# Full raw-Bass kernel for a two-stage residual GNN: edge setup, four gather and segment-sum phases, two normalisation passes

A Trainium2 kernel in raw Bass, reviewed for correctness before it was run.

## The reference

~~~python
import numpy as np
import jax
import jax.numpy as jnp
def _softmax(x, axis=-1):
    return jax.nn.softmax(x, axis=axis)
def _gelu(x):
    return jax.nn.gelu(x, approximate=True)
def _silu(x):
    return jax.nn.silu(x)
def _sigmoid(x):
    return jax.nn.sigmoid(x)
def _layernorm(x, axis=-1, eps=1e-05):
    m = jnp.mean(x, axis=axis, keepdims=True)
    v = jnp.var(x, axis=axis, keepdims=True)
    return (x - m) / jnp.sqrt(v + eps)
def _scatter_add(tgt, idx, src, axis=0):
    return tgt.at[idx].add(src)
def _segment_sum(src, seg, n):
    return jax.ops.segment_sum(src, seg, n)
kernel_name = 'mk_gnn_resnorm_d2_gnn_r8_aae140'
def setup_inputs(seed: int=0):
    np.random.seed(seed)
    _w = jnp.asarray
    def _rec_inputs():
        import jax
        import jax.numpy as jnp
        _gk = jax.random.key(seed)
        x = -0.0001655 + 1 * jax.random.normal(jax.random.fold_in(_gk, 1), (70839, 64), jnp.float32)
        src = jax.random.randint(jax.random.fold_in(_gk, 2), (141678,), 0, 70839, jnp.int32)
        dst = jnp.minimum((70839 * jax.random.uniform(jax.random.fold_in(_gk, 3), (141678,)) ** 2.0).astype(jnp.int32), 70838)
        _o = jnp.argsort(dst, stable=True)
        src = src[_o]
        dst = dst[_o]
        edge_attr_16 = -5.3897e-05 + 0.999841 * jax.random.normal(jax.random.fold_in(_gk, 12), (141678, 16), jnp.float32)
        edge_weight = jax.random.uniform(jax.random.fold_in(_gk, 14), (141678,), jnp.float32, 0.0, 1)
        return (x, src, dst, edge_attr_16, edge_weight)
    x, src, dst, edge_attr_16, edge_weight = _rec_inputs()
    def _L0_gnn_setup():
        import jax, jax.numpy as jnp
        import numpy as np
        N_NODES = 70839
        N_EDGES = 250000
        EMB_DIM = 64
        EPS = 1e-12
        key = jax.random.key(seed)
        k1, k2, k3, k4 = jax.random.split(key, 4)
        ego_embedding = jax.random.normal(k1, (N_NODES, EMB_DIM), dtype=jnp.float32)
        edge_weight = jax.random.uniform(k2, (N_EDGES,), dtype=jnp.float32)
        edge_src = jax.random.randint(k3, (N_EDGES,), 0, N_NODES, dtype=jnp.int32)
        edge_dst = jax.random.randint(k4, (N_EDGES,), 0, N_NODES, dtype=jnp.int32)
        return {'ego_embedding': ego_embedding, 'edge_weight': edge_weight, 'edge_src': edge_src, 'edge_dst': edge_dst}
    _L0_gnn_all = _L0_gnn_setup()
    _L0_gnn_in = {k: v for k, v in _L0_gnn_all.items() if k in ()}
    del _L0_gnn_all
    def _L1_gnn_setup():
        import jax, jax.numpy as jnp
        import numpy as np
        N, E, D, ED, H, O = (12500, 200000, 64, 16, 64, 64)
        key = jax.random.key(seed)
        ks = jax.random.split(key, 8)
        fan_in = 2 * D + ED
        s = 1.0 / np.sqrt(fan_in)
        return {'x': jax.random.normal(ks[0], (N, D), dtype=jnp.float32), 'edge_attr': jax.random.normal(ks[1], (E, ED), dtype=jnp.float32), 'edge_index': jax.random.randint(ks[2], (2, E), 0, N, dtype=jnp.int32), 'W1': jax.random.normal(ks[3], (fan_in, H), dtype=jnp.float32) * s, 'b1': jnp.zeros((H,), dtype=jnp.float32), 'W2': jax.random.normal(ks[4], (2 * H + ED, H), dtype=jnp.float32) * s, 'b2': jnp.zeros((H,), dtype=jnp.float32), 'W3': jax.random.normal(ks[5], (2 * H + ED, O), dtype=jnp.float32) * s, 'b3': jnp.zeros((O,), dtype=jnp.float32)}
    _L1_gnn_all = _L1_gnn_setup()
    _L1_gnn_in = {k: v for k, v in _L1_gnn_all.items() if k in ('W1', 'b1', 'W2', 'b2', 'W3', 'b3')}
    del _L1_gnn_all
    return {'x': x, 'src': src, 'dst': dst, 'edge_attr_16': edge_attr_16, 'edge_weight': edge_weight, 'L1_gnn_W1': _L1_gnn_in['W1'], 'L1_gnn_b1': _L1_gnn_in['b1'], 'L1_gnn_W2': _L1_gnn_in['W2'], 'L1_gnn_b2': _L1_gnn_in['b2'], 'L1_gnn_W3': _L1_gnn_in['W3'], 'L1_gnn_b3': _L1_gnn_in['b3']}
def reference(x, src, dst, edge_attr_16, edge_weight, L1_gnn_W1, L1_gnn_b1, L1_gnn_W2, L1_gnn_b2, L1_gnn_W3, L1_gnn_b3):
    import jax
    import jax.numpy as jnp
    def _L0_gnn_ref(ego_embedding, edge_weight, edge_src, edge_dst):
        import jax, jax.numpy as jnp
        import numpy as np
        N_NODES = 70839
        N_EDGES = 250000
        EMB_DIM = 64
        EPS = 1e-12
        m = ego_embedding[edge_src] * edge_weight[:, None]
        h = jax.ops.segment_sum(m, edge_dst, num_segments=N_NODES)
        norm = jnp.linalg.norm(h, axis=1, keepdims=True)
        return h / jnp.maximum(norm, EPS)
    def _L1_gnn_ref(x, edge_attr, edge_index, W1, b1, W2, b2, W3, b3):
        import jax, jax.numpy as jnp
        import numpy as np
        N, E, D, ED, H, O = (12500, 200000, 64, 16, 64, 64)
        src = edge_index[0]
        dst = edge_index[1]
        n_nodes = x.shape[0]
        def conv(h, W, b):
            m = jnp.concatenate([h[dst], h[src], edge_attr], axis=1) @ W + b
            return jax.ops.segment_sum(m, dst, num_segments=n_nodes)
        h = jax.nn.relu(conv(x, W1, b1))
        h = jax.nn.relu(conv(h, W2, b2))
        return conv(h, W3, b3)
    edge_index = jnp.stack([src, dst])
    x = _layernorm(x + _L0_gnn_ref(x, edge_weight, src, dst), axis=-1)
    x = _layernorm(x + _L1_gnn_ref(x, edge_attr_16, edge_index, L1_gnn_W1, L1_gnn_b1, L1_gnn_W2, L1_gnn_b2, L1_gnn_W3, L1_gnn_b3), axis=-1)
    return x
_drawn_inputs = setup_inputs
def setup_inputs(seed=0):
    import zlib
    import numpy as np
    out = dict(_drawn_inputs(seed))
    spreads = {'L1_gnn_b1': (0.0, 0.1), 'L1_gnn_b2': (0.0, 0.1), 'L1_gnn_b3': (0.0, 0.1)}
    factors = {}
    for name, (base, spread) in spreads.items():
        noise = np.random.default_rng([zlib.crc32(name.encode()), seed]).standard_normal(out[name].shape)
        drawn = base * np.exp(spread * noise) if base else spread * noise
        out[name] = jnp.asarray(drawn.astype(out[name].dtype))
    for name, factor in factors.items():
        out[name] = (out[name] * factor).astype(out[name].dtype)
    return out
~~~

## The kernel

A first version; none has passed the check yet.

The kernel turns each segment sum over sorted destinations into one-hot matmuls that accumulate per 128-node tile in four rotating PSUM banks. It uses linearity to apply the dense weights once per node tile: neighbour sums meet `w_src`, while degree-scaled own features, edge-attribute sums and degree meet `w_self`. The first phase also stores the attribute sums and degrees for the three convolutions. Node arrays between phases live in DRAM scratch padded to whole tiles, and every engine runs its own loop paced by counting semaphores.

~~~python
from contextlib import ExitStack
import concourse.bass as bass
from concourse import mybir
def gnn_residual_layernorm_kernel(nc, x, src, dst, edge_attr, edge_weight, convs, out):
    fp32 = mybir.dt.float32
    i32 = mybir.dt.int32
    ALU = mybir.AluOpType
    ACT = mybir.ActivationFunctionType
    AX = mybir.AxisListType
    ds = bass.ds
    P = 128
    N, D = x.shape
    E, ED = edge_attr.shape
    AD = ED + 1
    SELF = D + AD
    G = 8
    T_REAL = -(-E // P)
    NG = -(-T_REAL // G)
    T = NG * G
    CH = -(-T // P)
    K = -(-N // P)
    NP = K * P
    SHIFT = P.bit_length() - 1
    OH = 4
    NACC = 4
    SC = 8
    NSELF = 2 * SC
    EPS_NORM, EPS_LN = 1e-12, 1e-5
    norm_in = nc.dram_tensor("norm_in", [NP, D], fp32).ap()
    x1 = nc.dram_tensor("x1", [NP, D], fp32).ap()
    h1 = nc.dram_tensor("h1", [NP, D], fp32).ap()
    h2 = nc.dram_tensor("h2", [NP, D], fp32).ap()
    def tiles(ap):
        return ap.rearrange("(k p) d -> p k d", p=P)
    with ExitStack() as ctx:
        def sb(name, shape, dt=fp32):
            return ctx.enter_context(nc.sbuf_tensor(name, shape, dt))
        def sem(name):
            return ctx.enter_context(nc.semaphore(name))
        ident = sb("ident", [P, P])
        zeros = sb("zeros", [P, P])
        iota_i = sb("iota_i", [P, P], i32)
        iota = sb("iota", [P, P])
        base_i = sb("base_i", [P, K], i32)
        negbase = sb("negbase", [P, K])
        src_idx = sb("src_idx", [P, CH * P], i32)
        dst_f = sb("dst_f", [P, CH * P])
        ew = sb("ew", [P, CH * P])
        kh = sb("kh", [P, 1 + CH * P], i32)
        node_sums = sb("node_sums", [P, K, AD])
        weights = [(sb(f"w_src{n}", [D, D]), sb(f"w_self{n}", [SELF, D])) for n in range(len(convs))]
        psum = ctx.enter_context(nc.psum_tensor("psum", [P, 8, 512], fp32))
        setup(nc, locals())
        gather_phase(nc, locals(), "l0", x, norm_in, None, relu=False)
        norm_pass(nc, locals(), "n0", norm_in, x, x1, first=True)
        gather_phase(nc, locals(), "c1", x1, h1, weights[0], relu=True)
        gather_phase(nc, locals(), "c2", h1, h2, weights[1], relu=True)
        gather_phase(nc, locals(), "c3", h2, norm_in, weights[2], relu=False)
        norm_pass(nc, locals(), "n1", norm_in, x1, out, first=False)
class Names:
    def __init__(self, d):
        self.__dict__.update(d)
def setup(nc, env):
    v = Names(env)
    P, G, D, ED, CH, K, E = v.P, v.G, v.D, v.ED, v.CH, v.K, v.E
    fp32, i32, ALU = v.fp32, v.i32, v.ALU
    full = (CH - 1) * P
    rest_rows = E // P - full
    tail = E - (full + rest_rows) * P
    with ExitStack() as ctx:
        def sb(name, shape, dt=fp32):
            return ctx.enter_context(nc.sbuf_tensor(name, shape, dt))
        def sem(name):
            return ctx.enter_context(nc.semaphore(name))
        raw = {"dst": sb("dst_raw", [P, CH, P], i32), "src": sb("src_raw", [P, CH, P], i32),
               "ew": sb("ew_raw", [P, CH, P])}
        raw_f = {"dst": sb("dst_rawf", [P, CH, P]), "src": sb("src_rawf", [P, CH, P]), "ew": raw["ew"]}
        dst_i = sb("dst_i", [P, CH * P], i32)
        given = {"dst": v.dst, "src": v.src, "ew": v.edge_weight}
        padded, loaded, w_loaded = sem("padded"), {n: sem(f"loaded_{n}") for n in raw}, sem("w_loaded")
        consts, ident_ready, as_float = sem("consts"), sem("ident_ready"), sem("as_float")
        turned, taken, dst_int, shifted = sem("turned"), sem("taken"), sem("dst_int"), sem("shifted")
        block = ctx.enter_context(nc.Block())
        order = ["dst", "src", "ew"]
        loads_each = (full > 0) + (rest_rows > 0) + (tail > 0)
        @block.sync
        def _(sync):
            sync.wait_ge(padded, 3)
            for n in order:
                flat = given[n]
                if full:
                    sync.dma_start(raw[n][:, 0:CH - 1, :],
                                   flat[0:full * P].rearrange("(c p e) -> p c e", p=P, e=P)).then_inc(loaded[n], 16)
                if rest_rows:
                    sync.dma_start(raw[n][0:rest_rows, CH - 1, :],
                                   flat[full * P:(full + rest_rows) * P].rearrange("(p e) -> p e", e=P)).then_inc(loaded[n], 16)
                if tail:
                    sync.dma_start(raw[n][rest_rows:rest_rows + 1, CH - 1, 0:tail],
                                   flat[E - tail:E].rearrange("(p e) -> p e", p=1)).then_inc(loaded[n], 16)
            n_loads = 0
            for (w, b), (w_src, w_self) in zip(v.convs, v.weights):
                sync.dma_start(w_self[0:D, :], w[0:D, :]).then_inc(w_loaded, 16)
                sync.dma_start(w_src[:, :], w[D:2 * D, :]).then_inc(w_loaded, 16)
                sync.dma_start(w_self[D:D + ED, :], w[2 * D:2 * D + ED, :]).then_inc(w_loaded, 16)
                sync.dma_start(w_self[D + ED:D + ED + 1, :], b.rearrange("(a d) -> a d", a=1)).then_inc(w_loaded, 16)
                n_loads += 4
            sync.wait_ge(w_loaded, 16 * n_loads)
        @block.gpsimd
        def _(pool):
            pool.memset(raw["dst"][:, CH - 1, :], -1).then_inc(padded, 1)
            pool.memset(raw["src"][:, CH - 1, :], 0).then_inc(padded, 1)
            pool.memset(raw["ew"][:, CH - 1, :], 0.0).then_inc(padded, 1)
            pool.memset(v.ident[:, :], 0.0).then_inc(ident_ready, 1)
            pool.wait_ge(ident_ready, 1)
            pool.affine_select(out=v.ident[:, :], in_=v.ident[:, :], compare_op=ALU.not_equal, fill=1.0,
                               base=0, pattern=[[-1, P]], channel_multiplier=1).then_inc(ident_ready, 1)
            pool.iota(v.iota_i[:, :], pattern=[[1, P]], base=0, channel_multiplier=0).then_inc(consts, 1)
            pool.iota(v.base_i[:, :], pattern=[[-P, K]], base=0, channel_multiplier=0).then_inc(consts, 1)
            pool.memset(v.zeros[:, :], 0.0).then_inc(consts, 1)
        @block.tensor
        def _(pe):
            pe.wait_ge(ident_ready, 2)
            for i, n in enumerate(order):
                pe.wait_ge(as_float, i + 1)
                if i:
                    pe.wait_ge(taken, i)
                for c in range(CH):
                    last = nc.tensor.transpose(v.psum[:, c // 4, (c % 4) * P:(c % 4 + 1) * P],
                                               raw_f[n][:, c, :], v.ident[:, :])
                last.then_inc(turned, 1)
        @block.vector
        def _(dve):
            dve.wait_ge(consts, 3)
            nc.vector.tensor_copy(v.iota[:, :], v.iota_i[:, :])
            nc.vector.tensor_copy(v.negbase[:, :], v.base_i[:, :])
            banks = v.psum[:, 0:-(-CH // 4), :].rearrange("p b c -> p (b c)")[:, 0:CH * P]
            for i, n in enumerate(order):
                dve.wait_ge(loaded[n], 16 * loads_each)
                if n == "ew":
                    nc.vector.tensor_copy(v.zeros[0:1, 0:1], v.zeros[0:1, 0:1]).then_inc(as_float, 1)
                else:
                    nc.vector.tensor_copy(raw_f[n][:, :, :], raw[n][:, :, :]).then_inc(as_float, 1)
                dve.wait_ge(turned, i + 1)
                if n == "dst":
                    nc.vector.tensor_copy(v.dst_f[:, :], banks)
                    nc.vector.tensor_copy(dst_i[:, :], banks).then_inc(taken, 1)
                    dve.wait_ge(taken, 1)
                    nc.vector.tensor_scalar(v.kh[:, 1:1 + CH * P], dst_i[:, :], v.SHIFT, None,
                                            ALU.arith_shift_right).then_inc(shifted, 1)
                    dve.wait_ge(shifted, 1)
                    nc.vector.memset(v.kh[:, 0:1], 0)
                    nc.vector.memset(v.kh[:, v.T_REAL:1 + CH * P], K - 1)
                elif n == "src":
                    nc.vector.tensor_copy(v.src_idx[:, :], banks).then_inc(taken, 1)
                else:
                    nc.vector.tensor_copy(v.ew[:, :], banks).then_inc(taken, 1)
    nc.all_engine_barrier()
def gather_phase(nc, env, name, table, result, weights, relu):
    v = Names(env)
    P, G, D, ED, AD, SELF, K, NG = v.P, v.G, v.D, v.ED, v.AD, v.SELF, v.K, v.NG
    OH, NACC, SC, NSELF = v.OH, v.NACC, v.SC, v.NSELF
    fp32, i32, ALU, ACT, ds = v.fp32, v.i32, v.ALU, v.ACT, v.ds
    first = weights is None
    result_t, table_t = v.tiles(result), None if first else v.tiles(table)
    PAIRS = NG // 2
    ODD = NG % 2
    with ExitStack() as ctx:
        def sb(n, shape, dt=fp32):
            return ctx.enter_context(nc.sbuf_tensor(f"{name}_{n}", shape, dt))
        def sem(n):
            return ctx.enter_context(nc.semaphore(f"{name}_{n}"))
        rows = sb("rows", [P, 2, G, D])
        idx = sb("idx", [P, 2, G], i32)
        onehot = sb("onehot", [P, OH, P])
        sums_t = sb("sums_t", [D, P])
        side_t = sb("side_t", [SELF, P])
        result_sb = sb("result_sb", [P, 2, D])
        if first:
            attr = sb("attr", [P, 2, G, AD])
            weighted = sb("weighted", [P, OH, P])
        else:
            own = sb("own", [P, NSELF, D])
            side = sb("side", [P, SELF])
        acc = v.psum[:, 0:NACC, :]
        dense_ps = v.psum[:, NACC:NACC + 2, :]
        scrap = v.psum[0:1, 7, 0:1]
        idx_ready = sem("idx_ready")
        gathered = [sem("gathered0"), sem("gathered1")]
        attr_loaded = [sem("attr_loaded0"), sem("attr_loaded1")]
        attr_one = sem("attr_one")
        group_used = sem("group_used")
        onehot_free = sem("onehot_free")
        onehot_made = sem("onehot_made")
        onehot_ready = sem("onehot_ready")
        opened = sem("opened")
        evacuated = sem("evacuated")
        dense_done = sem("dense_done")
        result_taken = sem("result_taken")
        stored = [sem("stored0"), sem("stored1")]
        own_loaded, own_ready, side_ready = sem("own_loaded"), sem("own_ready"), sem("side_ready")
        block = ctx.enter_context(nc.Block())
        @block.gpsimd
        def _(pool):
            if first:
                pool.memset(attr[:, :, :, :], 1.0).then_inc(attr_one, 1)
            def gather_group(i, half):
                g = 2 * i + half
                pool.wait_ge(group_used, g + 1)
                pool.tensor_copy(idx[:, half, :], v.src_idx[:, ds(g * G, G)]).then_inc(idx_ready, 1)
                pool.wait_ge(idx_ready, g + 1)
                pool.wait_ge(group_used, 1)
                for j in range(G):
                    pool.indirect_dma_start(rows[:, half, j, :], None, table[:, :],
                                            bass.IndirectOffsetOnAxis(ap=idx[:, half, j:j + 1], axis=0)
                                            ).then_inc(gathered[half], 16)
            with pool.Fori(0, PAIRS) as i:
                gather_group(i, 0)
                gather_group(i, 1)
            if ODD:
                gather_group(PAIRS, 0)
        @block.sync
        def _(sync):
            if first:
                def load_attr(i, half, n_tiles=G, n_edges=None):
                    g = 2 * i + half
                    sync.wait_ge(group_used, g + 1)
                    n = n_tiles if n_edges is None else n_edges // P
                    if n:
                        sync.dma_start(attr[:, half, 0:n, 0:ED],
                                       v.edge_attr[ds(g * G * P, n * P), :].rearrange("(j p) d -> p j d", p=P)
                                       ).then_inc(attr_loaded[half], 16)
                    if n_edges is not None and n_edges % P:
                        sync.dma_start(attr[0:n_edges % P, half, n, 0:ED],
                                       v.edge_attr[v.E - n_edges % P:v.E, :]).then_inc(attr_loaded[half], 16)
                sync.wait_ge(attr_one, 1)
                whole = v.E // (G * P)
                with sync.Fori(0, whole // 2) as i:
                    load_attr(i, 0)
                    load_attr(i, 1)
                if whole % 2:
                    load_attr(whole // 2, 0)
                if v.E % (G * P):
                    load_attr(whole // 2, whole % 2, 0, v.E % (G * P))
            else:
                def load_own(c, n, half):
                    sync.dma_start(own[:, half * SC:half * SC + n, :], table_t[:, ds(c * SC, n), :]
                                   ).then_inc(own_loaded, 16)
                    sync.wait_ge(own_loaded, 16 * (c + 1))
                    sync.sem_inc(own_ready, n)
                def reload_own(c, n, half):
                    sync.wait_ge(side_ready, (c - 1) * SC)
                    load_own(c, n, half)
                chunks = K // SC
                load_own(0, SC, 0)
                load_own(1, SC, 1)
                with sync.Fori(1, chunks // 2) as i:
                    reload_own(2 * i, SC, 0)
                    reload_own(2 * i + 1, SC, 1)
                if chunks % 2:
                    reload_own(chunks - 1, SC, 0)
                if K % SC:
                    reload_own(chunks, K % SC, chunks % 2)
        @block.vector
        def _(dve):
            def make_onehot(t, k):
                s = t + k
                dve.wait_ge(onehot_free, s + 1)
                made = nc.vector.tensor_scalar(onehot[:, ds(s % OH, 1), :].rearrange("p a n -> p (a n)"), v.iota[:, :],
                                               v.dst_f[:, ds(t, 1)], v.negbase[:, ds(k, 1)],
                                               ALU.subtract, ALU.is_equal)
                if first:
                    made.then_inc(onehot_made, 1)
                    dve.wait_ge(onehot_made, s + 1)
                    nc.vector.tensor_scalar(weighted[:, ds(s % OH, 1), :].rearrange("p a n -> p (a n)"),
                                            onehot[:, ds(s % OH, 1), :].rearrange("p a n -> p (a n)"),
                                            v.ew[:, ds(t, 1)], None, ALU.mult).then_inc(onehot_ready, 1)
                else:
                    made.then_inc(onehot_ready, 1)
            def make_side(k):
                if first:
                    return
                dve.wait_ge(own_ready, k + 1)
                dve.wait_ge(opened, k)
                nc.vector.tensor_scalar(side[:, 0:D], own[:, ds(k % NSELF, 1), :].rearrange("p a d -> p (a d)"),
                                        v.node_sums[:, ds(k, 1), ED:AD].rearrange("p a d -> p (a d)"), None, ALU.mult)
                nc.vector.tensor_copy(side[:, D:SELF],
                                      v.node_sums[:, ds(k, 1), :].rearrange("p a d -> p (a d)")).then_inc(side_ready, 1)
            make_side(0)
            with dve.Fori(0, v.T) as t:
                k_first = dve.value_load(v.kh[P - 1:P, ds(t, 1)], min_val=0, max_val=K - 1)
                k_last = dve.value_load(v.kh[P - 1:P, ds(t + 1, 1)], min_val=0, max_val=K - 1)
                make_onehot(t, k_first)
                with dve.If(k_last > k_first):
                    with dve.Fori(k_first + 1, k_last + 1) as k:
                        make_side(k)
                        make_onehot(t, k)
        @block.tensor
        def _(pe):
            def slot(k):
                return ds(k % NACC, 1)
            def add_pair(t, k, half, j):
                s = t + k
                pe.wait_ge(onehot_ready, s + 1)
                if first:
                    nc.tensor.matmul(acc[0:D, slot(k), 0:P], rows[:, half, j, :], weighted[:, ds(s % OH, 1), :],
                                     start=False, stop=True, skip_group_check=True)
                    nc.tensor.matmul(acc[0:AD, slot(k), P:2 * P], attr[:, half, j, :], onehot[:, ds(s % OH, 1), :],
                                     start=False, stop=True, skip_group_check=True).then_inc(onehot_free, 1)
                else:
                    nc.tensor.matmul(acc[0:D, slot(k), 0:P], rows[:, half, j, :], onehot[:, ds(s % OH, 1), :],
                                     start=False, stop=True, skip_group_check=True).then_inc(onehot_free, 1)
            def open_tile(k):
                pe.wait_ge(evacuated, k + 1)
                if first:
                    nc.tensor.matmul(acc[0:D, slot(k), 0:P], v.zeros[:, 0:D], v.zeros[:, :],
                                     start=True, stop=True, skip_group_check=True).then_inc(opened, 1)
                else:
                    pe.wait_ge(side_ready, k + 1)
                    nc.tensor.matmul(acc[0:SELF, slot(k), P:2 * P], side[:, :], v.ident[:, :],
                                     start=True, stop=True, skip_group_check=True).then_inc(opened, 1)
            def dense(k):
                pe.wait_ge(evacuated, NACC + k + 1)
                pe.wait_ge(result_taken, k + 1)
                out_k = dense_ps[:, ds(k % 2, 1), 0:D]
                if first:
                    nc.tensor.matmul(out_k, sums_t[:, :], v.ident[0:D, 0:D], start=True, stop=True,
                                     skip_group_check=True)
                    nc.tensor.matmul(dense_ps[:, ds(k % 2, 1), D:SELF], side_t[0:AD, :], v.ident[0:AD, 0:AD],
                                     start=True, stop=True, skip_group_check=True).then_inc(dense_done, 1)
                else:
                    nc.tensor.matmul(out_k, sums_t[:, :], weights[0][:, :], start=True, stop=False,
                                     skip_group_check=True)
                    nc.tensor.matmul(out_k, side_t[:, :], weights[1][:, :], start=False, stop=True,
                                     skip_group_check=True).then_inc(dense_done, 1)
            def group(i, half):
                g = 2 * i + half
                pe.wait_ge(gathered[half], 16 * G * (i + 1))
                if first:
                    pe.wait_ge(attr_loaded[half], attr_count(i, half))
                for j in range(G):
                    t = g * G + j
                    k_first = pe.value_load(v.kh[P - 1:P, ds(t, 1)], min_val=0, max_val=K - 1)
                    k_last = pe.value_load(v.kh[P - 1:P, ds(t + 1, 1)], min_val=0, max_val=K - 1)
                    add_pair(t, k_first, half, j)
                    with pe.If(k_last > k_first):
                        with pe.Fori(k_first + 1, k_last + 1) as k:
                            open_tile(k)
                            add_pair(t, k, half, j)
                            dense(k - 1)
                nc.tensor.matmul(scrap, v.zeros[:, 0:1], v.zeros[:, 0:1], start=True, stop=True
                                 ).then_inc(group_used, 1)
            def attr_count(i, half):
                return 16 * (i + 1)
            pe.sem_inc(group_used, 2)
            pe.sem_inc(onehot_free, OH)
            open_tile(0)
            with pe.Fori(0, PAIRS) as i:
                group(i, 0)
                group(i, 1)
            if ODD:
                if first and v.E % (G * P) > P and v.E % P:
                    pe.wait_ge(attr_loaded[0], 16 * (PAIRS + 2))
                group(PAIRS, 0)
            nc.tensor.matmul(scrap, v.zeros[:, 0:1], v.zeros[:, 0:1], start=True, stop=True).then_inc(opened, 1)
            dense(K - 1)
        @block.scalar
        def _(act):
            def evacuate(k):
                act.wait_ge(opened, k + 2)
                act.wait_ge(dense_done, k)
                side_rows = AD if first else SELF
                nc.scalar.activation(sums_t[:, :], acc[0:D, ds(k % NACC, 1), 0:P].rearrange("p a n -> p (a n)"), ACT.Copy)
                nc.scalar.activation(side_t[0:side_rows, :],
                                     acc[0:side_rows, ds(k % NACC, 1), P:2 * P].rearrange("p a n -> p (a n)"), ACT.Copy
                                     ).then_inc(evacuated, 1)
            def finish(k, i, b):
                act.wait_ge(dense_done, k + 1)
                act.wait_ge(stored[b], 16 * i)
                if first:
                    nc.scalar.activation(v.node_sums[:, ds(k, 1), :].rearrange("p a d -> p (a d)"), dense_ps[:, b, D:SELF], ACT.Copy)
                nc.scalar.activation(result_sb[:, b, :], dense_ps[:, b, 0:D], ACT.Relu if relu else ACT.Copy
                                     ).then_inc(result_taken, 1)
                act.wait_ge(result_taken, 2 + k + 1)
                act.dma_start(result_t[:, ds(k, 1), :], result_sb[:, b:b + 1, :]).then_inc(stored[b], 16)
            act.preload_act_table(ACT.Relu)
            act.sem_inc(evacuated, NACC)
            act.sem_inc(result_taken, 2)
            evacuate(0)
            with act.Fori(0, (K - 1) // 2) as i:
                evacuate(2 * i + 1)
                finish(2 * i, i, 0)
                evacuate(2 * i + 2)
                finish(2 * i + 1, i, 1)
            for k in range(2 * ((K - 1) // 2), K):
                if k + 1 < K:
                    evacuate(k + 1)
                finish(k, k // 2, k % 2)
            act.wait_ge(stored[0], 16 * -(-K // 2))
            act.wait_ge(stored[1], 16 * (K // 2))
    nc.all_engine_barrier()
def norm_pass(nc, env, name, summed, residual, result, first):
    v = Names(env)
    P, N, D = v.P, v.N, v.D
    fp32, ALU, ACT, AX = v.fp32, v.ALU, v.ACT, v.AX
    per = N // P
    rest = N - per * P
    C = max(c for c in range(1, 80) if per % c == 0)
    steps = [(n * C, C, P) for n in range(per // C)] + ([(None, 1, rest)] if rest else [])
    def view(ap, step):
        at, c, parts = step
        if at is None:
            return ap[per * P:N, :].rearrange("(p c) d -> p c d", c=1)
        return ap[0:per * P, :].rearrange("(p c) d -> p c d", p=P)[:, at:at + c, :]
    with ExitStack() as ctx:
        def sb(n, shape, dt=fp32):
            return ctx.enter_context(nc.sbuf_tensor(f"{name}_{n}", shape, dt))
        def sem(n):
            return ctx.enter_context(nc.semaphore(f"{name}_{n}"))
        a = sb("a", [P, 2, C, D])
        b = sb("b", [P, 2, C, D])
        sq = sb("sq", [P, C, D])
        small = sb("small", [P, 8, C])
        eps = sb("eps", [P, 1])
        loaded = [sem("loaded0"), sem("loaded1")]
        stored = [sem("stored0"), sem("stored1")]
        squared, rooted, chain, reduced, done = sem("squared"), sem("rooted"), sem("chain"), sem("reduced"), sem("done")
        block = ctx.enter_context(nc.Block())
        SQ = 2 if first else 1
        @block.sync
        def _(sync):
            for n, step in enumerate(steps):
                _, c, parts = step
                if n >= 2:
                    sync.wait_ge(stored[n % 2], 16 * (n // 2))
                sync.dma_start(a[0:parts, n % 2, 0:c, :], view(summed, step)).then_inc(loaded[n % 2], 16)
                sync.dma_start(b[0:parts, n % 2, 0:c, :], view(residual, step)).then_inc(loaded[n % 2], 16)
        @block.scalar
        def _(act):
            for n, (_, c, parts) in enumerate(steps):
                h = a[0:parts, n % 2, 0:c, :]
                if first:
                    act.wait_ge(loaded[n % 2], 32 * (n // 2 + 1))
                    act.wait_ge(reduced, SQ * n)
                    nc.scalar.activation(sq[0:parts, 0:c, :], h, ACT.Square).then_inc(squared, 1)
                    act.wait_ge(reduced, SQ * n + 1)
                    nc.scalar.activation(small[0:parts, 1, 0:c], small[0:parts, 0, 0:c], ACT.Sqrt).then_inc(rooted, 1)
                act.wait_ge(chain, n + 1)
                nc.scalar.activation(sq[0:parts, 0:c, :], h, ACT.Square).then_inc(squared, 1)
                act.wait_ge(reduced, SQ * (n + 1))
                nc.scalar.activation(small[0:parts, 5, 0:c], small[0:parts, 4, 0:c], ACT.Sqrt,
                                     bias=eps[0:parts, :], scale=1.0 / D).then_inc(rooted, 1)
                act.wait_ge(done, n + 1)
                act.dma_start(view(result, steps[n]), h).then_inc(stored[n % 2], 16)
            act.wait_ge(stored[0], 16 * -(-len(steps) // 2))
            act.wait_ge(stored[1], 16 * (len(steps) // 2))
        step_sem = sem("step")
        @block.vector
        def _(dve):
            count = [0]
            def link(instruction):
                count[0] += 1
                instruction.then_inc(step_sem, 1)
                dve.wait_ge(step_sem, count[0])
            link(nc.vector.memset(eps[:, :], v.EPS_LN))
            for n, (_, c, parts) in enumerate(steps):
                h, r = a[0:parts, n % 2, 0:c, :], b[0:parts, n % 2, 0:c, :]
                s = sq[0:parts, 0:c, :]
                def col(i):
                    return small[0:parts, i, 0:c]
                def wide(i):
                    return small[0:parts, i, 0:c].rearrange("p (c a) -> p c a", a=1).to_broadcast([parts, c, D])
                dve.wait_ge(loaded[n % 2], 32 * (n // 2 + 1))
                if first:
                    dve.wait_ge(squared, SQ * n + 1)
                    nc.vector.reduce_sum(col(0), s, axis=AX.X).then_inc(reduced, 1)
                    dve.wait_ge(rooted, SQ * n + 1)
                    link(nc.vector.tensor_scalar(col(2), col(1), v.EPS_NORM, None, ALU.max))
                    link(nc.vector.reciprocal(col(2), col(2)))
                    link(nc.vector.tensor_tensor(h, h, wide(2), ALU.mult))
                link(nc.vector.tensor_tensor(h, h, r, ALU.add))
                link(nc.vector.reduce_sum(col(3), h, axis=AX.X))
                link(nc.vector.tensor_scalar(col(3), col(3), 1.0 / D, None, ALU.mult))
                nc.vector.tensor_tensor(h, h, wide(3), ALU.subtract).then_inc(chain, 1)
                dve.wait_ge(squared, SQ * (n + 1))
                nc.vector.reduce_sum(col(4), s, axis=AX.X).then_inc(reduced, 1)
                dve.wait_ge(rooted, SQ * (n + 1))
                link(nc.vector.reciprocal(col(6), col(5)))
                nc.vector.tensor_tensor(h, h, wide(6), ALU.mult).then_inc(done, 1)
    nc.all_engine_barrier()
def kernel(**inputs):
    import numpy as np
    import concourse.bacc as bacc
    from concourse.bass_utils import run_bass_kernel_spmd
    nc = bacc.Bacc("TRN2", target_bir_lowering=False, num_devices=1)
    arrays, args = {}, {}
    for name, value in inputs.items():
        a = np.ascontiguousarray(value)
        arrays[f"in_{name}"] = a
        args[name] = nc.dram_tensor(f"in_{name}", a.shape, mybir.dt.from_np(a.dtype), kind="ExternalInput").ap()
    shape = inputs["x"].shape
    out = nc.dram_tensor("out", shape, mybir.dt.float32, kind="ExternalOutput").ap()
    convs = [(args[f"L1_gnn_W{n}"], args[f"L1_gnn_b{n}"]) for n in (1, 2, 3)]
    gnn_residual_layernorm_kernel(nc, args["x"], args["src"], args["dst"], args["edge_attr_16"],
                                  args["edge_weight"], convs, out)
    r = run_bass_kernel_spmd(nc, [arrays], core_ids=[0])
    return r.results[0]["out"]
~~~

## The check

The check is the build for the chip, then a run in the instruction-level simulator with its race detector on. The run must end, and the outputs must be finite and agree with the reference within bounds. The ways it can end:

A. it passes
B. a data race: two accesses to the same memory (SBUF, PSUM or DRAM) that nothing orders, a PSUM bank conflict among them
C. a semaphore race: a wait that different increments can meet, or an increment or clear that is not ordered with a wait and can change what the wait sees
D. deadlock or hang: instructions wait on each other for ever, whether the build finds the cycle, the simulator stops, or the run times out
E. NaN or inf turns up in an output or on the way
F. wrong values: finite, but they differ from the reference by more than the check allows
G. a read of memory that was never written or still holds another tile's data, or an access out of bounds
H. the build refuses the kernel: no space, an operand or instruction that the hardware rules do not allow, or a check of the builder such as low-precision accumulation
I. the chip stops the program with an error

## The review, before the run

Sizes: E=141678, T_REAL=1107, NG=139, T=1112, CH=9, N=70839, K=554, NP=70912. Hence PAIRS=69 and ODD=1. The last node tile starts at row 70784 and holds 55 real rows.

**Least trusted: the padding rows of `x1`.** `x1` is allocated as `[NP, D]` scratch. Its only writer is the first `norm_pass`. With per=553, C=79 and rest=55, that pass writes seven steps covering rows 0..70783, then `ap[per * P:N, :]`, rows 70784..70838. Nothing writes rows 70839..70911.

Phase c1 reads them. `reload_own(chunks, K % SC, chunks % 2)` is `reload_own(69, 2, 1)`. It loads `table_t[:, ds(c * SC, n), :]`, tiles 552 and 553 over all 128 partitions. Partitions 55..127 of tile 553 are the 73 unwritten rows, which the simulator fills with NaN.

A zero degree does not mask them. `make_side(553)` multiplies `own` by `node_sums[..., ED:AD]`, and NaN times 0 is NaN. `open_tile(553)` then contracts `side` with `ident` over the partitions, so each output column sums NaN times 0 from those partitions. All 128 columns of the first 64 rows of the transposed block become NaN. `dense(553)` carries this to all 128 rows of h1 tile 553, including the 55 real nodes. Later phases and the final normalisation keep it in `out`.

The other tables do not start this fault. `x` is only gathered by valid indices. `h1` and `h2` are stored as whole tiles by `finish`.

**Setup: safe.**
- `padded` reaches 3 before the loads. Each `loaded[n]` gets 3×16 and is awaited in full.
- Padding dst is -1, and n+1 never equals -128k, so its one-hot is zero. Padding src gathers row 0.
- `kh[:, 1107:]` is set to 553, overriding the shifted -1 on partition 127.
- Nine transposes fill the 1152 PSUM columns that are read. `taken` protects their reuse.

**Gather counts: safe.**
- s=t+k runs over 0..1664 without gaps on both DVE and PE. `onehot_free` starts at 4, so pair s waits for pair s-4.
- `group_used` starts at 2, giving correct double buffering of `rows`, `idx` and `attr`. Each group waits for the full `16 * G * (i + 1)`.
- Attributes: 69 loads per half, then two partial loads of 256 and 110 edges. `attr_loaded[0]` ends at 16*71, matching `16 * (PAIRS + 2)`. Stale attribute rows are finite and meet zero one-hots.
- `opened` ends at 555, which `evacuate(553)` needs. `evacuated` starts at 4 and `result_taken` at 2, matching four accumulator banks and two dense banks.
- ACT evacuates k+1 before finishing k. Of ACT's work, PE's `dense(k)` needs only `evacuate(k)` and `finish(k-2)`, so there is no cycle.
- `own` chunk c waits for `side_ready >= (c-1)*8`, so chunk c-2 is consumed before it is overwritten.

**PSUM: safe.** `open_tile` uses `start=True`, which clears the written-bits of the bank in its quadrants. The `start=False` adds overwrite where the bits are clear and accumulate where they are set, consistent with the Trainium skill's PSUM page. ACT reads tile k only after tile k+1 is opened, when PE is in other banks.

**Norm passes: safe.** Two loads per half are awaited as 32. `stored` guards reuse of `a` and `b`. `chain`, `squared`, `reduced` and `rooted` order the shared `sq` and `small`, and `link` orders dependent DVE operations. A zero norm gives 0 times 1e12, which is 0.

**Algebra and space: safe.** The `w_self` rows (dst, attr, bias) match `side` (degree·h, attribute sums, degree). SBUF peaks near 170 KiB per partition.

**Residual doubts.** `step_sem` is created after the Block. Matmul operands also carry an extra unit dimension that the builder must accept. The NaN might be reported as an uninitialised read instead of a non-finite value.

Chances: A 5%, B 4%, C 4%, D 3%, E 57%, F 3%, G 18%, H 5%, I 1%.

Forecast: E

## The result

The version produced NaN or inf.

~~~text
NonfiniteError: x1 has 4672 nan elements, 28.515625%
~~~

## The repair

A later version passed the same check. Against the failing version:

~~~diff
--- before.py
+++ after.py
@@ -77,6 +77,7 @@
         raw_f = {"dst": sb("dst_rawf", [P, CH, P]), "src": sb("src_rawf", [P, CH, P]), "ew": raw["ew"]}
         dst_i = sb("dst_i", [P, CH * P], i32)
         given = {"dst": v.dst, "src": v.src, "ew": v.edge_weight}
+        x1_padded = sem("x1_padded")
         padded, loaded, w_loaded = sem("padded"), {n: sem(f"loaded_{n}") for n in raw}, sem("w_loaded")
         consts, ident_ready, as_float = sem("consts"), sem("ident_ready"), sem("as_float")
         turned, taken, dst_int, shifted = sem("turned"), sem("taken"), sem("dst_int"), sem("shifted")
@@ -105,6 +106,10 @@
                 sync.dma_start(w_self[D + ED:D + ED + 1, :], b.rearrange("(a d) -> a d", a=1)).then_inc(w_loaded, 16)
                 n_loads += 4
             sync.wait_ge(w_loaded, 16 * n_loads)
+            if v.NP > v.N:
+                sync.wait_ge(consts, 3)
+                sync.dma_start(v.x1[v.N:v.NP, :], v.zeros[0:v.NP - v.N, 0:D]).then_inc(x1_padded, 16)
+                sync.wait_ge(x1_padded, 16)
         @block.gpsimd
         def _(pool):
             pool.memset(raw["dst"][:, CH - 1, :], -1).then_inc(padded, 1)
@@ -137,7 +142,7 @@
             for i, n in enumerate(order):
                 dve.wait_ge(loaded[n], 16 * loads_each)
                 if n == "ew":
-                    nc.vector.tensor_copy(v.zeros[0:1, 0:1], v.zeros[0:1, 0:1]).then_inc(as_float, 1)
+                    dve.sem_inc(as_float, 1)
                 else:
                     nc.vector.tensor_copy(raw_f[n][:, :, :], raw[n][:, :, :]).then_inc(as_float, 1)
                 dve.wait_ge(turned, i + 1)
@@ -162,15 +167,15 @@
     fp32, i32, ALU, ACT, ds = v.fp32, v.i32, v.ALU, v.ACT, v.ds
     first = weights is None
     result_t, table_t = v.tiles(result), None if first else v.tiles(table)
-    PAIRS = NG // 2
-    ODD = NG % 2
+    PAIRS = (NG - 1) // 2
+    LAST = range(2 * PAIRS, NG)
     with ExitStack() as ctx:
         def sb(n, shape, dt=fp32):
             return ctx.enter_context(nc.sbuf_tensor(f"{name}_{n}", shape, dt))
         def sem(n):
             return ctx.enter_context(nc.semaphore(f"{name}_{n}"))
         rows = sb("rows", [P, 2, G, D])
-        idx = sb("idx", [P, 2, G], i32)
+        idx = sb("idx", [P, 4, G], i32)
         onehot = sb("onehot", [P, OH, P])
         sums_t = sb("sums_t", [D, P])
         side_t = sb("side_t", [SELF, P])
@@ -187,7 +192,8 @@
         idx_ready = sem("idx_ready")
         gathered = [sem("gathered0"), sem("gathered1")]
         attr_loaded = [sem("attr_loaded0"), sem("attr_loaded1")]
-        attr_one = sem("attr_one")
+        last_attr_loaded, attr_one = sem("last_attr_loaded"), sem("attr_one")
+        n_last = v.E - (NG - 1) * G * P
         group_used = sem("group_used")
         onehot_free = sem("onehot_free")
         onehot_made = sem("onehot_made")
@@ -203,44 +209,50 @@
         def _(pool):
             if first:
                 pool.memset(attr[:, :, :, :], 1.0).then_inc(attr_one, 1)
-            def gather_group(i, half):
-                g = 2 * i + half
+            def copy_indices(g, slot):
+                pool.tensor_copy(idx[:, slot, :], v.src_idx[:, ds(g * G, G)]).then_inc(idx_ready, 1)
+            def gather_group(i, quarter, last=False):
+                g = 4 * i + quarter
                 pool.wait_ge(group_used, g + 1)
-                pool.tensor_copy(idx[:, half, :], v.src_idx[:, ds(g * G, G)]).then_inc(idx_ready, 1)
                 pool.wait_ge(idx_ready, g + 1)
-                pool.wait_ge(group_used, 1)
+                if not last:
+                    copy_indices(g + 1, (quarter + 1) % 4)
                 for j in range(G):
-                    pool.indirect_dma_start(rows[:, half, j, :], None, table[:, :],
-                                            bass.IndirectOffsetOnAxis(ap=idx[:, half, j:j + 1], axis=0)
-                                            ).then_inc(gathered[half], 16)
-            with pool.Fori(0, PAIRS) as i:
-                gather_group(i, 0)
-                gather_group(i, 1)
-            if ODD:
-                gather_group(PAIRS, 0)
+                    pool.indirect_dma_start(rows[:, quarter % 2, j, :], None, table[:, :],
+                                            bass.IndirectOffsetOnAxis(ap=idx[:, quarter, j:j + 1], axis=0)
+                                            ).then_inc(gathered[quarter % 2], 16)
+            copy_indices(0, 0)
+            quads = (NG - 1) // 4
+            if quads:
+                with pool.Fori(0, quads) as i:
+                    for quarter in range(4):
+                        gather_group(i, quarter)
+            for g in range(4 * quads, NG):
+                gather_group(g // 4, g % 4, last=g == NG - 1)
         @block.sync
         def _(sync):
             if first:
-                def load_attr(i, half, n_tiles=G, n_edges=None):
+                def load_attr(i, half):
                     g = 2 * i + half
                     sync.wait_ge(group_used, g + 1)
-                    n = n_tiles if n_edges is None else n_edges // P
-                    if n:
-                        sync.dma_start(attr[:, half, 0:n, 0:ED],
-                                       v.edge_attr[ds(g * G * P, n * P), :].rearrange("(j p) d -> p j d", p=P)
-                                       ).then_inc(attr_loaded[half], 16)
-                    if n_edges is not None and n_edges % P:
-                        sync.dma_start(attr[0:n_edges % P, half, n, 0:ED],
-                                       v.edge_attr[v.E - n_edges % P:v.E, :]).then_inc(attr_loaded[half], 16)
+                    sync.dma_start(attr[:, half, :, 0:ED],
+                                   v.edge_attr[ds(g * G * P, G * P), :].rearrange("(j p) d -> p j d", p=P)
+                                   ).then_inc(attr_loaded[half], 16)
                 sync.wait_ge(attr_one, 1)
-                whole = v.E // (G * P)
-                with sync.Fori(0, whole // 2) as i:
+                with sync.Fori(0, PAIRS) as i:
                     load_attr(i, 0)
                     load_attr(i, 1)
-                if whole % 2:
-                    load_attr(whole // 2, 0)
-                if v.E % (G * P):
-                    load_attr(whole // 2, whole % 2, 0, v.E % (G * P))
+                for g in LAST[:-1]:
+                    load_attr(g // 2, g % 2)
+                sync.wait_ge(group_used, NG)
+                begin, half, n = (NG - 1) * G * P, (NG - 1) % 2, n_last // P
+                if n:
+                    sync.dma_start(attr[:, half, 0:n, 0:ED],
+                                   v.edge_attr[begin:begin + n * P, :].rearrange("(j p) d -> p j d", p=P)
+                                   ).then_inc(last_attr_loaded, 16)
+                if n_last % P:
+                    sync.dma_start(attr[0:n_last % P, half, n, 0:ED],
+                                   v.edge_attr[begin + n * P:v.E, :]).then_inc(last_attr_loaded, 16)
             else:
                 def load_own(c, n, half):
                     sync.dma_start(own[:, half * SC:half * SC + n, :], table_t[:, ds(c * SC, n), :]
@@ -332,11 +344,13 @@
                                      skip_group_check=True)
                     nc.tensor.matmul(out_k, side_t[:, :], weights[1][:, :], start=False, stop=True,
                                      skip_group_check=True).then_inc(dense_done, 1)
-            def group(i, half):
+            def group(i, half, last=False):
                 g = 2 * i + half
                 pe.wait_ge(gathered[half], 16 * G * (i + 1))
-                if first:
-                    pe.wait_ge(attr_loaded[half], attr_count(i, half))
+                if first and last:
+                    pe.wait_ge(last_attr_loaded, 16 * ((n_last >= P) + (n_last % P > 0)))
+                elif first:
+                    pe.wait_ge(attr_loaded[half], 16 * (i + 1))
                 for j in range(G):
                     t = g * G + j
                     k_first = pe.value_load(v.kh[P - 1:P, ds(t, 1)], min_val=0, max_val=K - 1)
@@ -349,18 +363,14 @@
                             dense(k - 1)
                 nc.tensor.matmul(scrap, v.zeros[:, 0:1], v.zeros[:, 0:1], start=True, stop=True
                                  ).then_inc(group_used, 1)
-            def attr_count(i, half):
-                return 16 * (i + 1)
             pe.sem_inc(group_used, 2)
             pe.sem_inc(onehot_free, OH)
             open_tile(0)
             with pe.Fori(0, PAIRS) as i:
                 group(i, 0)
                 group(i, 1)
-            if ODD:
-                if first and v.E % (G * P) > P and v.E % P:
-                    pe.wait_ge(attr_loaded[0], 16 * (PAIRS + 2))
-                group(PAIRS, 0)
+            for g in LAST:
+                group(g // 2, g % 2, last=g == NG - 1)
             nc.tensor.matmul(scrap, v.zeros[:, 0:1], v.zeros[:, 0:1], start=True, stop=True).then_inc(opened, 1)
             dense(K - 1)
         @block.scalar
~~~

## Which parts matter

Each of these was run through the same check:

- only the part of the repair at lines 80 to 80 (from `padded, loaded, w_loaded = sem("padded"), {n: sem(f"loaded_{n}") for n`) of the failing version: produced NaN or inf, as before
- only the part of the repair at lines 190 to 220 (from `attr_one = sem("attr_one")`) of the failing version: was refused by the build ("IndexError: index 2 for dimension 1 is out of range [0, 2) for [128, 2, 8]. Note bass does not support negative indexing. /   line 203, in gather_phase: @block.gpsimd /   line 224, in _: gather_group(i, quarter)")
- the repair without its part at lines 108 to 140 (from `@block.gpsimd`) of the failing version: produced NaN or inf, as before

## Why

**The fault.** `x1` is allocated with padding, `nc.dram_tensor("x1", [NP, D], fp32)`, where NP = 554·128 = 70912 and N = 70839. Its only writer is the first `norm_pass`. Its steps cover `ap[0:per * P, :]` with per = 553, that is rows 0 to 70783, and then `ap[per * P:N, :]`, rows 70784 to 70838. No instruction writes rows 70839 to 70911, which are 73 rows of 64 values.

Phase c1 reads `x1` in whole tiles. K = 554 and SC = 8 give 69 full chunks and a remainder of 2. After chunk 68, the last call is `reload_own(chunks, K % SC, chunks % 2)`, which is `reload_own(69, 2, 1)`. It loads `table_t[:, ds(c * SC, n), :]`, tiles 552 and 553, over all 128 partitions.

**The message.** The tool names no instruction, but the arithmetic does. 73·64 = 4672, the count of NaN elements. The two-tile load holds 2·128·64 = 16384 elements, and 4672/16384 = 28.515625%. Both figures match that load exactly, and the unwritten rows hold the simulator's NaN.

A zero degree in `make_side` would not have cleaned them, because NaN times 0 is NaN. The identity matmul in `open_tile` would then have spread the NaN over the whole tile. The message concerns `x1` itself, so that later spread is derived from the code and not shown by the run.

**The cure.** In `setup`, the repair adds `sync.dma_start(v.x1[v.N:v.NP, :], v.zeros[0:v.NP - v.N, 0:D])`.
- It waits for `consts` at 3, so `zeros` is filled first.
- It waits for `x1_padded` at 16, so the zeros have landed before SP passes the barrier that ends `setup`.
- The rows it writes are disjoint from those of `norm_pass`.
- The padding nodes then contribute 0·0 to `side`, so this is a true cure and not a silenced check.

**What the runs of parts decide.** The repair without its part at lines 108 to 140, which holds this DMA and the changed `ew` branch, gave NaN or inf as before. That part is therefore necessary. The part at line 80 alone only creates the semaphore `x1_padded`, and NaN or inf remained.

Replacing the copy of `v.zeros[0:1, 0:1]` onto itself by `dve.sem_inc(as_float, 1)` belongs with the new DMA. Otherwise VectorE would write `zeros` while the DMA may be reading it. That reason comes from the code; the change by itself was not run.

**What has nothing to do with this fault.** The four index slots, `copy_indices`, `quads`, `last_attr_loaded`, `LAST` and the reworked `load_attr` touch gathers and edge attributes, not the unwritten rows of `x1`; the gathers take only valid indices. The part at lines 190 to 220 alone was refused by the build, because its slot index 2 exceeds the old `idx` shape `[P, 2, G]`. That run says nothing about the NaN.

**Not settled.** The padding DMA with its semaphore and the `sem_inc` change, without the index and attribute rework, was not run. Whether the failing version held a second fault behind this one, which the rework removes, is therefore open.

## On a chip

On a chip the 73 rows would hold whatever that DRAM held before. Finite leftovers would be multiplied by a degree of 0 and vanish, but NaN or inf bits would make NaN in all rows that `dense` forms for the last tile in phase c1, including its 55 real nodes. This rests on the code; nothing shown says what unwritten DRAM contains.

## The review in hindsight

The forecast and the cause were right. The deciding step was to set the writer's range against the reader's: `norm_pass` ends at `ap[per * P:N, :]`, while `reload_own(69, 2, 1)` takes tiles 552 and 553 over all partitions. That left exactly 73 rows without a writer.

The second useful step was to refuse the comfort of the zero degree: "NaN times 0 is NaN".

One point went further than the run shows. The review reached the non-finite result by following the NaN through `make_side`, `open_tile` and `dense` to `out`. The check objected earlier, to `x1` itself, with numbers that fit the two-tile load. The review did leave the form of the report open under its residual doubts.

The review called the gather counts safe, attributes included. The runs do not settle that, because the repair also reworks those parts and no run isolates them.

## What to carry to other kernels

When a DRAM scratch tensor is padded to whole tiles, compare each writer's last row with each reader's last row. A pass that writes only the N real rows does not serve a reader that loads whole tiles. Do not rely on a zero factor to hide unwritten rows, since NaN times 0 is NaN; write the padding once and order that write before the first reader. A share of bad elements in a message can identify the access: here 4672 of 16384 is 73 rows of a two-tile load.
